# A change to a kernel

A Trainium2 kernel in raw Bass. Each change is traced through the code before it is run; then its result is given, and at the end why.

## The inputs

The reference program's inputs, by name, type and shape:

~~~text
x: float32 [8, 512, 288]
cond_1152: float32 [8, 288]
L0_cond_P: float32 [288, 64]
L0_cond_W: float32 [2016, 288]
L0_cond_b: float32 [2016]
L1_cond_w_adaln: float32 [288, 1728]
L1_cond_b_adaln: float32 [1728]
L1_cond_w_qkv: float32 [288, 864]
L1_cond_b_qkv: float32 [864]
L1_cond_w_proj: float32 [288, 288]
L1_cond_b_proj: float32 [288]
L1_cond_w_gate: float32 [288, 4]
L1_cond_w1: float32 [4, 288, 1152]
L1_cond_b1: float32 [4, 1152]
L1_cond_w2: float32 [4, 1152, 288]
L1_cond_b2: float32 [4, 288]
~~~

## The kernel

This version passes the check below. Parts that the changes do not touch are left out, as marked.

~~~python
from contextlib import ExitStack
import concourse.bass as bass
from concourse import mybir
F32 = mybir.dt.float32
F32R = mybir.dt.float32r
BF16 = mybir.dt.bfloat16
ALU = mybir.AluOpType
ACT = mybir.ActivationFunctionType
AX = mybir.AxisListType
NB, T, C = 8, 512, 288
NT = T // 128
D = 64
CH = 96
NCH = C // CH
NH = 16
HD = C // NH
HP = 7
MT = 5
MROWS = [HP * HD] * 4 + [2 * C - 4 * HP * HD]
NPAIR = 6
KROWS = NPAIR * HD
NPART = 3
SCALE = HD ** -0.5
NE = 4
HID = 1152
HT = HID // 128
# ... lines 27 to 32 stand in the diff
FLAGS_SPREAD, A2_DONE, A3_DONE, A4_DONE, RT_DONE, VT_DONE = range(1, 7)
SKEW_DONE, ROWSUM_DONE, FLAGS_DONE, SCALED_DONE, B2_DONE, H1_DONE, R_DONE, X_DONE = range(1, 9)
UP_DONE, DIAG_DONE = range(1, 3)
def vf_step(piece):
# ... lines 37 to 43 left out
def build(nc, x, condT, P, WT, bU, w_adaln, b_adaln, w_qkv, b_qkv, w_proj, b_proj, w_gate, w1, b1T, w2, b2, out):
# ... lines 45 to 48 left out
    qk_d = nc.dram_tensor("qk_scratch", (2 * NH, NPART, HD, T), BF16).ap()
    xn_d = nc.dram_tensor("xn_scratch", (NB, 128, 5, T), F32).ap()
    with ExitStack() as ctx:
        def sb(name, shape, dt=F32, c=ctx):
            return c.enter_context(nc.sbuf_tensor(name, shape, dt))
        def sem(name):
            return ctx.enter_context(nc.semaphore(name))
        R = [ctx.enter_context(nc.psum_tensor(f"ringR{k}", [128, 512], F32)) for k in range(2)]
        ST = [ctx.enter_context(nc.psum_tensor(f"ringS{k}", [128, 2, 512], F32)) for k in range(2)]
        OB = [ctx.enter_context(nc.psum_tensor(f"bankO{k}", [128, 512], F32)) for k in range(2)]
        bank = [R[0][:], R[1][:], ST[0][:, 0], ST[0][:, 1], ST[1][:, 0], ST[1][:, 1], OB[0][:], OB[1][:]]
# ... lines 60 to 65 stand in the diff
        ab = ctx.enter_context(ExitStack())
        wqh = sb("wqh", [128, 3, 3 * C], F32R, ab)
        wql = sb("wql", [128, 2, 3 * C], F32R, ab)
        wp = sb("wp", [CH, NCH, C], F32, ab)
# ... lines 70 to 73 left out
        bv = sb("bv", [128, C], F32, ab)
# ... lines 75 to 117 left out
        fq = sb("fq", [NB, NSQ], F32, a)
        dg = sb("dg", [NB, NB, NSQ + 1], F32, a)
        fsb = sb("fsb", [D, NB, NSQ + 1], F32, a)
        Gs = sb("Gs", [D, NB, C], F32, a)
# ... lines 122 to 133 stand in the diff
        rstd = sb("rstd", [128, 2, NT], F32, ab)
        xh = sb("xh", [128, NT, XW], F32, ab)
        F = sb("F", [128, 3, T], F32, ab)
        Hh = sb("Hh", [128, 3, T], F32R, ab)
        Hl = sb("Hl", [128, 2, T], F32R, ab)
        Nh = sb("Nh", [128, 3, T], F32R, ab)
        Nl = sb("Nl", [128, 2, T], F32R, ab)
        QF = sb("QF", [128, 2, T], F32, ab)
        prt = sb("prt", [128, 2, NPART, T], BF16, ab)
        mx = sb("mx", [128, NT, NH // NT, NT], F32, ab)
        mr = sb("mr", [128, 16], F32, ab)
        mp = sb("mp", [128, NPART, 16], BF16, ab)
        mTs = sb("mTs", [48, 2, 128], BF16, ab)
        rec = sb("rec", [128, 2, NT, 2], F32, ab)
        o = sb("o", [128, NT, C], F32, ab)
        gat = sb("gat", [128, 2, C], F32, ab)
# ... lines 150 to 152 left out
        yt = sb("yt", [128, 2, C], F32, ab)
# ... lines 154 to 167 left out
        xn = sb("xn", [128, 2, 5, T], F32R)
        gc = sb("gc", [128, 2, C])
        GF = sb("GF", [128, 3, T])
        Gh = sb("Gh", [128, 3, T], F32R)
        Gl = sb("Gl", [128, 3, T], F32R)
        et = sb("et", [128, 4, C])
        names = """const ld_P ld_cond ld_wad ld_misc ld_wq ld_bU
 e_silu s_silu p_mods mods p_gates gates mod_out gate_out p_vf vf_ready vf_out up_in expm_pool expm_ps expm_dve expm_act
 p_sq sq_ready rotm p_rot rot_ready rot_out
 qrE qrD sigma upd a0 V_ready XT_ready p_Y Y_ready p_X p_U U_ready
# ... lines 178 to 190 stand in the diff
        ld_xn = [sem(f"ld_xn{k}") for k in range(2)]
        ld_gc = [sem(f"ld_gc{k}") for k in range(2)]
        yout = sem("y_stored")
        block = ctx.enter_context(nc.Block())
        def fixed(i, n):
            return isinstance(i, int) and i == n
        def parts_stored(i, m):
            return (i * (3 - m % 2) + (m // 2 + 1)) * NPART * 16
        tok = OB[1][:, 0:NT * 2 * VW].rearrange("p (t s d) -> p t s d", t=NT, s=2)
        def m1_bank(t):
            return (ST[0][:, 0, :], ST[0][:, 1, :], ST[1][:, 0, :])[t % 3]
        def m2_bank(t):
            return (R[0][:], R[1][:], OB[0][:], OB[1][:])[t]
        def behind(i, h, n, first):
# ... lines 205 to 210 stand in the diff
            engine.sem_inc(S["apart"], 1)
        def bc(ap, shape):
            return ap.to_broadcast(shape)
        @block.sync
        def _(sp):
# ... lines 216 to 245 left out
            for m in range(MT):
                sp.dma_start(bqk[0:MROWS[m], m:m + 1],
                             b_qkv[m * HP * HD:m * HP * HD + MROWS[m]].rearrange("(p o) -> p o", o=1)).then_inc(S["ld_misc"], 16)
            sp.dma_start(bv[:], b_qkv[2 * C:3 * C].partition_broadcast(128)).then_inc(S["ld_misc"], 16)
# ... lines 250 to 338 left out
            sp.wait_ge(S["x2_2"], NB * NT)
# ... lines 340 to 379 left out
        def _(pool):
            chain = [0]
            def link(ins):
                chain[0] += 1
                ins.then_inc(S["pch"], 1)
                pool.wait_ge(S["pch"], chain[0])
            link(pool.memset(ident[:], 0.0))
            link(pool.affine_select(out=ident[:], in_=ident[:], compare_op=ALU.not_equal, fill=1.0, base=0,
                                    pattern=[[-1, 128]], channel_multiplier=1))
# ... lines 389 to 394 stand in the diff
                                    pattern=[[-1, D]], channel_multiplier=1))
            link(pool.memset(striu[:], 1.0))
            link(pool.affine_select(out=striu[:], in_=striu[:], compare_op=ALU.is_gt, fill=0.0, base=0,
                                    pattern=[[1, D]], channel_multiplier=-1))
# ... lines 399 to 405 left out
            pool.tensor_tensor(sT[:], cT[:], eT[:], ALU.mult).then_inc(S["s_silu"], 1)
            pool.wait_ge(S["up_in"], 16)
            pool.wait_ge(S["ld_bU"], 16)
            pool.tensor_tensor(Ab[:], Ab[:], bc(bUs[:].unsqueeze(1), [D, NB, D]), ALU.add).then_inc(S["expm_pool"], 1)
            pool.wait_ge(S["expm_dve"], FLAGS_DONE)
            pool.tensor_tensor(dg[:], bc(ident[0:NB, 0:NB].unsqueeze(2), [NB, NB, NSQ + 1]),
                               bc(fs[:].unsqueeze(1), [NB, NB, NSQ + 1]), ALU.mult).then_inc(S["expm_pool"], 1)
# ... lines 413 to 418 left out
            link(pool.tensor_tensor(wql[:], wqr[:, 0:2, :], wqh[:, 0:2, :].bitcast(F32), ALU.subtract))
            link(pool.tensor_tensor(wgl[:], wgr[:, 0:2, :], wgh[:, 0:2, :].bitcast(F32), ALU.subtract))
            link(pool.tensor_tensor(wqh[64:96, 2, :], wqr[64:96, 2, :], wqh[64:96, 2, :].bitcast(F32), ALU.subtract))
            pool.tensor_tensor(wgh[64:96, 2, :], wgr[64:96, 2, :], wgh[64:96, 2, :].bitcast(F32), ALU.subtract)\
                .then_inc(S["wq_split"], 1)
            pool.wait_ge(S["sq_ready"], 2 * NSQ)
            pool.tensor_tensor(RT[:], RT[:], bc(ident[0:D, 0:D].unsqueeze(1), [D, NB, D]), ALU.subtract).then_inc(S["rotm"], 1)
            pool.wait_ge(S["rot_out"], 16)
            pool.wait_ge(S["mod_out"], 16)
            pool.wait_ge(S["gate_out"], 16)
# ... lines 429 to 437 stand in the diff
                wait_apart(pool, chain_sem, i + 1)
                pool.tensor_tensor(rstd[:, k], ve[:, k], nhalf[:], ALU.pow).then_inc(out_sem, 1)
            def split_front(i):
                for c in range(3):
                    rows = 128 if c < 2 else STACK
                    wait_apart(pool, S["hF"], i * 3 + c + 1)
                    if c == 0 and not fixed(i, 0):
                        wait_apart(pool, S["v_ps"], i * NT)
                    pool.tensor_copy(Hh[0:rows, c, :], F[0:rows, c, :]).then_inc(S["hHi"], 1)
                pool.wait_ge(S["hHi"], i * 4 + 3)
                pool.tensor_tensor(Hh[32:64, 2, :], F[32:64, 2, :], Hh[32:64, 2, :].bitcast(F32), ALU.subtract)\
                    .then_inc(S["hHi"], 1)
            def last_parts(i, tiles=range(MT)):
                for m in tiles:
                    pool.wait_ge(S["qkm"], i * MT + m + 1)
                    pool.tensor_tensor(prt[0:MROWS[m], m % 2, 2, :], QF[0:MROWS[m], m % 2, :],
                                       prt[0:MROWS[m], m % 2, 1, :], ALU.subtract).then_inc(S["qkl"], 1)
            def split_tail(i):
                for c in range(3):
                    rows = 128 if c < 2 else STACK
                    wait_apart(pool, S["nF"], i * 3 + c + 1)
                    if c == 0 and not fixed(i, 0):
                        pool.wait_ge(S["xn_out"], i * 48)
                        wait_apart(pool, S["gl_ps"], i)
                    pool.tensor_copy(Nh[0:rows, c, :], F[0:rows, c, :]).then_inc(S["nHi"], 1)
                pool.wait_ge(S["nHi"], i * 4 + 3)
# ... lines 464 to 479 stand in the diff
            sequence(0, first=True)
            sequence(1, second=True)
# ... lines 482 to 487 stand in the diff
            pool.wait_ge(S["x2_2"], NB * NT)
            def split_expert(e):
                for t in range(HT):
                    wait_apart(pool, wraw[t], e * 80 + 80)
                    if not (isinstance(e, int) and e == 0):
# ... lines 493 to 498 left out
                    pool.tensor_tensor(w1l[:, t], wr[:, t, 0:2, :], w1h[:, t, 0:2, :].bitcast(F32), ALU.subtract)\
                        .then_inc(S["w_lo"], 1)
                    pool.wait_ge(S["w_lo"], e * (3 * HT) + (3 * t + 1))
                    pool.tensor_tensor(w1h[64:96, t, 2, :], wr[64:96, t, 2, :], w1h[64:96, t, 2, :].bitcast(F32),
                                       ALU.subtract).then_inc(S["w_lo"], 1)
# ... lines 504 to 510 left out
        def _(act):
            act.wait_ge(S["ld_cond"], 16)
            act.activation(eT[:], cT[:], ACT.Exp, scale=-1.0).then_inc(S["e_silu"], 1)
            def side(k):
                for n in range(8):
                    if k == vf_step(3 * n + 2):
                        act.wait_ge(S["p_vf"], n + 1)
                        act.activation(vf[:, n * 512:(n + 1) * 512], bank[2 + n % 2][0:NB, :], ACT.Copy).then_inc(S["vf_ready"], 1)
                if k == MODS_AT[-1]:
                    act.wait_ge(S["p_mods"], 1)
                    for s in range(4):
                        for c, rows in ((slice(0, 2), 128), (slice(2, 3), STACK)):
# ... lines 523 to 525 left out
                            act.activation(dst, src, ACT.Copy, bias=float(s % 2)).then_inc(S["mods"], 1)
                if k in GATES_AT:
                    g = GATES_AT.index(k)
                    act.wait_ge(S["p_gates"], g + 1)
                    act.activation(gts[:, g, :], bank[6 + g][0:NB, 0:C], ACT.Copy).then_inc(S["gates"], 1)
                if k == 22:
                    act.wait_ge(S["expm_ps"], PS_FS)
                    act.activation(fsb[:], bank[4][0:D, 0:NB * (NSQ + 1)].rearrange("p (b t) -> p b t", b=NB),
                                   ACT.Copy).then_inc(S["expm_act"], 1)
# ... lines 535 to 549 left out
            for j in range(D):
                act.wait_ge(S["qrD"], j + 1)
                act.activation(sc[:, 0:1], R[0][0:CH, j:j + 1], ACT.Sqrt).then_inc(S["sigma"], 1)
                side(j)
                if j + 1 < D:
                    act.wait_ge(S["upd"], 3 * j + 1)
                    act.activation(a0m[:, (j + 1) % 2:(j + 1) % 2 + 1], A[:, 0, j + 1:j + 2], ACT.Identity,
                                   scale=maskge[:, j + 1:j + 2]).then_inc(S["a0"], 1)
            act.wait_ge(S["expm_ps"], PS_VT)
            act.activation(VT[:], bank[2][0:D, 0:C], ACT.Copy).then_inc(S["expm_act"], 1)
            act.wait_ge(S["expm_ps"], PS_XT)
            act.activation(XX[:, 1, :], bank[3][0:D, 0:D], ACT.Copy).then_inc(S["XT_ready"], 1)
# ... lines 562 to 565 left out
            for b in range(NB):
                act.wait_ge(S["p_rot"], b + 1)
                act.activation(Gs[:, b, :], bank[b][0:D, 0:C], ACT.Copy).then_inc(S["rot_ready"], 1)
# ... lines 569 to 571 left out
            def xT_out(i):
                for c in range(NCH):
                    act.wait_ge(S["xT_ps"], i * 3 + c + 1)
                    act.activation(xT[:, c, :], R[c % 2][0:CH, :], ACT.Copy).then_inc(S["xT_sb"], 1)
            def z_out(i):
                act.wait_ge(S["z_ps"], i + 1)
                act.activation(zT[:], R[1][0:D, :], ACT.Copy).then_inc(S["z_sb"], 1)
            def hT_out(i, nosplit=False):
                act.wait_ge(S["ld_modf"], i * 16 + 16)
                for c in range(3):
                    rows = 128 if c < 2 else STACK
                    act.wait_ge(S["hT_ps"], i * 3 + c + 1)
                    if c == 0 and not fixed(i, 0):
                        act.wait_ge(S["hHi"], i * 4)
                        act.wait_ge(S["hLo"], i * 2)
                        if not fixed(i, 1):
                            act.wait_ge(S["nHi"], (i - 2) * 4)
                            act.wait_ge(S["nLo"], (i - 2) * 2)
                    act.activation(F[0:rows, c, :], R[c % 2][0:rows, :], ACT.Identity, scale=modf[0:rows, 3 + c:4 + c],
                                   bias=modf[0:rows, c:c + 1]).then_inc(S["hF"], 1)
            def qk_out(i, tiles=range(MT)):
                for m in tiles:
                    rows = MROWS[m]
                    act.wait_ge(S["qk_ps"], i * MT + m + 1)
                    if m >= 2:
                        act.wait_ge(S["qkl"], i * MT + (m - 1))
                        act.wait_ge(parts_out[m % 2], parts_stored(i, m - 2))
                    elif not fixed(i, 0):
                        act.wait_ge(S["qkl"], i * MT)
                        act.wait_ge(parts_out[m % 2], parts_stored(i - 1, 4 - m % 2))
                    src = R[(m + 1) % 2][0:rows, :]
                    act.activation(QF[0:rows, m % 2, :], src, ACT.Identity, bias=bqk[0:rows, m:m + 1]).then_inc(S["qkF"], 1)
                    act.activation(prt[0:rows, m % 2, 0, :], src, ACT.Identity, bias=bqk[0:rows, m:m + 1])\
                        .then_inc(S["qkh"], 1)
            def mT_out(i, q):
                act.wait_ge(S["mT_ps"], i * 4 + q + 1)
                if q >= 2 or not fixed(i, 0):
                    act.wait_ge(m_in[q % 2], (i * 2 + q // 2) * 16)
                act.activation(mTs[:, q % 2, :], R[0][0:48, 0:64].bitcast(BF16), ACT.Copy).then_inc(S["mT_sb"], 1)
            def exps(i, h, k):
# ... lines 612 to 624 stand in the diff
                    act.activation(xT[:, c, :], R[c % 2][0:CH, :], ACT.Copy).then_inc(S["oT_sb"], 1)
            def nT_out(i):
                act.wait_ge(S["ld_modn"], i * 16 + 16)
                for c in range(3):
                    rows = 128 if c < 2 else STACK
                    act.wait_ge(S["nT_ps"], i * 3 + c + 1)
                    if c == 0:
                        act.wait_ge(S["nHi"], i * 4)
                        act.wait_ge(S["nLo"], i * 2)
                        fronts = i + 3 if not isinstance(i, int) else min(i + 3, NB)
                        act.wait_ge(S["hHi"], fronts * 4)
                        act.wait_ge(S["hLo"], fronts * 2)
                    act.activation(F[0:rows, c, :], R[c % 2][0:rows, :], ACT.Identity,
                                   scale=modn[0:rows, 9 + c:10 + c], bias=modn[0:rows, 6 + c:7 + c]).then_inc(S["nF"], 1)
            def gate_exp(i):
                act.wait_ge(S["top"], i + 1)
                act.activation(m12[:, 3, :], m12[:, 2, :], ACT.Exp).then_inc(S["g_exp"], 1)
            def cwT_out(i):
                act.wait_ge(S["cwT_ps"], i + 1)
                act.activation(zT[0:NE, :], R[0][0:NE, :], ACT.Copy).then_inc(S["cwT_sb"], 1)
            def sequence(i, first=False, second=False, last=False):
                for h in range(NH):
                    if h == 4 and not (first or second):
                        cwT_out(i - 2)
                    st, av = behind(i, h, 8, first), behind(i, h, 10, first)
                    if st:
                        exps(*st, 0)
                    if av:
                        av_out(*av)
                    if st:
                        exps(*st, 1)
                    if h % 4 == 0 and (h or not first):
# ... lines 657 to 696 left out
            act.wait_ge(S["x2_2"], NB * NT)
# ... lines 698 to 719 left out
        def _(v):
            chain = [0]
            def link(ins):
                chain[0] += 1
                ins.then_inc(S["dch"], 1)
                v.wait_ge(S["dch"], chain[0])
# ... lines 726 to 814 left out
            v.tensor_scalar(Y[:], VT[:, 0:D], dd[:, 3:4], None, ALU.mult).then_inc(S["Y_ready"], 1)
            for k in range(6):
                v.wait_ge(S["p_Y"], k + 1)
                v.tensor_tensor(Y[:], Y[:], bank[5][0:D, 0:D], ALU.add).then_inc(S["Y_ready"], 1)
            v.wait_ge(S["p_U"], 2)
            pu = bank[6][0:CH, 0:NCH * D].rearrange("p (t d) -> p t d", t=NCH)
            v.tensor_scalar(U[:, 1:NCH, :], pu[:, 1:NCH, :], -1.0, None, ALU.mult).then_inc(S["U_ready"], 1)
            v.scalar_tensor_tensor(U[:, 0, :], pu[:, 0, :], -1.0, ident[0:CH, 0:D], ALU.mult, ALU.add).then_inc(S["U_ready"], 1)
            v.tensor_scalar(UT[:, D:C], bank[7][0:D, D:C], -1.0, None, ALU.mult).then_inc(S["U_ready"], 1)
# ... lines 824 to 826 left out
            v.wait_ge(S["vones"], 2)
            def xrot(i):
                v.wait_ge(S["ld_x"], i * 16 + 16)
                for t in range(NT):
                    v.wait_ge(S["delta_ps"], i * NT + t + 1)
                    v.tensor_tensor(X2[:, i, t, :], R[t % 2][:, 0:C], xin[:, t, :], ALU.add).then_inc(S["xrot"], 1)
# ... lines 833 to 835 left out
                for t in range(NT):
                    wait_apart(v, S["bst"], i * NT + t + 1)
                    v.bn_aggr(mv[:, 0, t, :], st6[:, 0, t, :]).then_inc(S["mvf"], 1)
            def normalise(i, k, ready, done):
                v.wait_ge(ready, i + 1)
                for t in range(NT):
                    v.tensor_scalar(xh[:, t, 0:256], X2[:, i, t, 0:256], mv[:, k, t, 0:1], rstd[:, k, t:t + 1],
                                    ALU.subtract, ALU.mult).then_inc(done, 1)
                    last = X2[:, i, t, 256:C]
                    v.tensor_scalar(xh[:, t, 256:XW].rearrange("p (r n) -> p r n", r=3),
                                    bc(last.unsqueeze(1), [128, 3, 32]), mv[:, k, t, 0:1], rstd[:, k, t:t + 1],
                                    ALU.subtract, ALU.mult).then_inc(done, 1)
            def norm_front(i):
# ... lines 849 to 852 left out
                normalise(i, 0, S["rstd_f"], S["xh_f1"])
            def h_lo(i):
                if not (isinstance(i, int) and i == 0):
                    v.wait_ge(S["v_ps"], i * NT)
                for c in range(2):
                    v.wait_ge(S["hHi"], i * 4 + c + 1)
                    v.tensor_tensor(Hl[:, c, :], F[:, c, :], Hh[:, c, :].bitcast(F32), ALU.subtract).then_inc(S["hLo"], 1)
            def qk_parts(i, tiles=range(MT)):
                for m in tiles:
                    rows, s = MROWS[m], m % 2
                    v.wait_ge(S["qkF"], i * MT + m + 1)
                    v.wait_ge(S["qkh"], i * MT + m + 1)
                    v.tensor_tensor(QF[0:rows, s, :], QF[0:rows, s, :], prt[0:rows, s, 0, :], ALU.subtract)\
                        .then_inc(S["qkr"], 1)
                    v.wait_ge(S["qkr"], i * MT + m + 1)
# ... lines 868 to 877 stand in the diff
                    v.wait_ge(S["s_ps"], i * 64 + (4 * h + t + 1))
                    v.tensor_reduce(mx[:, q, s, t:t + 1], R[t % 2][:], AX.X, ALU.max, negate=True).then_inc(S["smax"], 1)
            def max_parts(i, q):
                v.wait_ge(S["smax"], i * 64 + 16 * (q + 1))
                if q:
                    v.wait_ge(S["mT_ps"], i * 4 + q)
                else:
                    v.wait_ge(S["mT_ps"], i * 4)
                m = mx[:, q].rearrange("p h t -> p (h t)")
                first = i * 16 + 4 * q
                v.tensor_copy(mp[:, 0, :], m).then_inc(S["mparts"], 1)
                v.wait_ge(S["mparts"], first + 1)
                v.tensor_tensor(mr[:], m, mp[:, 0, :], ALU.subtract).then_inc(S["mparts"], 1)
                v.wait_ge(S["mparts"], first + 2)
                v.tensor_copy(mp[:, 1, :], mr[:]).then_inc(S["mparts"], 1)
                v.wait_ge(S["mparts"], first + 3)
                v.tensor_tensor(mp[:, 2, :], mr[:], mp[:, 1, :], ALU.subtract).then_inc(S["mparts"], 1)
            def o_out(i, p):
                v.wait_ge(S["tok_ps"], i * NH + 2 * p + 2)
                src = tok
                v.reciprocal(rec[:, p % 2], src[:, :, :, HD]).then_inc(S["orec"], 1)
                v.wait_ge(S["orec"], i * 8 + p + 1)
                if p == 0:
                    v.wait_ge(S["oT_ps"], i * 3)
                v.tensor_tensor(o[:, :, 2 * p * HD:2 * (p + 1) * HD].rearrange("p t (s d) -> p t s d", s=2),
                                src[:, :, :, 0:HD], bc(rec[:, p % 2].unsqueeze(3), [128, NT, 2, HD]), ALU.mult)\
                    .then_inc(S["o_sb"], 1)
            def x2_attn(i):
                v.wait_ge(S["ld_gat"], i * 16 + 16)
                for pair in range(2):
                    two, base = (2 * pair, 2 * pair + 1), i * 8 + 4 * pair
                    for t in two:
                        v.wait_ge(S["proj_ps"], i * NT + t + 1)
                        v.tensor_tensor(yt[:, t % 2, :], R[t % 2][:, 0:C], bp[:], ALU.add).then_inc(S["yg"], 1)
                    for t in two:
                        v.wait_ge(S["yg"], base + (t % 2 + 1))
                        v.tensor_tensor(yt[:, t % 2, :], yt[:, t % 2, :], gat[:, 0, :], ALU.mult).then_inc(S["yg"], 1)
                    for t in two:
                        v.wait_ge(S["yg"], base + (t % 2 + 3))
                        v.tensor_tensor(X2[:, i, t, :], X2[:, i, t, :], yt[:, t % 2, :], ALU.add).then_inc(S["x2_1"], 1)
                    for t in two:
                        wait_apart(v, S["x2_1"], i * NT + t + 1)
                        v.bn_stats(st6[:, 1, t, :], X2[:, i, t, :]).then_inc(S["bst2"], 1)
                for t in range(NT):
                    wait_apart(v, S["bst2"], i * NT + t + 1)
                    v.bn_aggr(mv[:, 1, t, :], st6[:, 1, t, :]).then_inc(S["mvn"], 1)
            def norm_tail(i):
                v.wait_ge(S["nT_ps"], i * 3)
                fronts = i + 3 if not isinstance(i, int) else min(i + 3, NB)
                v.wait_ge(S["hT_ps"], fronts * 3)
                normalise(i, 1, S["rstd_n"], S["xh_n"])
            def n_lo(i):
                for c in range(2):
                    v.wait_ge(S["nHi"], i * 4 + c + 1)
                    v.tensor_tensor(Nl[:, c, :], F[:, c, :], Nh[:, c, :].bitcast(F32), ALU.subtract).then_inc(S["nLo"], 1)
            def seq(base, per):
                n = [0]
                def step(ins):
                    n[0] += 1
                    ins.then_inc(S["lgc"], 1)
                    v.wait_ge(S["lgc"], base * per + n[0])
# ... lines 939 to 947 left out
            def top2(i):
# ... lines 949 to 958 left out
                v.tensor_tensor(m12[:, 2, :], m12[:, 1, :], m12[:, 0, :], ALU.subtract).then_inc(S["top"], 1)
                assert n[0] == NLG
            def weights(i):
                v.wait_ge(S["g_exp"], i + 1)
                w = S["cw_ready"]
                v.tensor_scalar(m12[:, 0, :], m12[:, 3, :], 1.0, None, ALU.add).then_inc(w, 1)
# ... lines 965 to 967 left out
                v.tensor_tensor(k2[:], k2[:], bc(m12[:, 3, :].unsqueeze(2), [128, NT, NE]), ALU.mult).then_inc(w, 1)
                v.wait_ge(w, i * 6 + 3)
                v.tensor_tensor(k1[:], k1[:], k2[:], ALU.add).then_inc(w, 1)
                v.wait_ge(w, i * 6 + 4)
                v.tensor_tensor(cw[:, i], k1[:], bc(m12[:, 1, :].unsqueeze(2), [128, NT, NE]), ALU.mult).then_inc(w, 1)
                v.tensor_tensor(lg[:], k1[:], bc(m12[:, 1, :].unsqueeze(2), [128, NT, NE]), ALU.mult).then_inc(w, 1)
            def b2_add(i):
                for t in range(NT):
                    v.wait_ge(S["b2_ps"], i * NT + t + 1)
                    v.tensor_tensor(yt[:, t % 2, :], R[(t + 1) % 2][:, 0:C], gat[:, 1, :], ALU.mult).then_inc(S["b2g"], 1)
                    v.wait_ge(S["b2g"], i * NT + t + 1)
                    v.tensor_tensor(X2[:, i, t, :], X2[:, i, t, :], yt[:, t % 2, :], ALU.add).then_inc(S["x2_2"], 1)
            def sequence(i, first=False, second=False, last=False):
# ... lines 981 to 986 stand in the diff
                    if h in (12, 14):
                        o_out(i, (h - 12) // 2)
                    if h % 2 == 0 and h <= 10 and not first:
                        o_out(i - 1, h // 2 + 2)
                    if h == 2 and not (first or second):
# ... lines 992 to 1000 left out
                    if h in QK_AT and not last:
                        qk_parts(i + 1, QK_AT[h])
                    if h == 13 and not first:
                        x2_attn(i - 1)
                    if h == 14 and not first:
                        norm_tail(i - 1)
                    if h == 15 and not first:
# ... lines 1008 to 1011 left out
            qk_parts(0)
            sequence(0, first=True)
            sequence(1, second=True)
# ... lines 1015 to 1022 stand in the diff
                    b2_add(NB - 2)
            x2_attn(NB - 1)
            norm_tail(NB - 1)
            n_lo(NB - 1)
            top2(NB - 1)
            weights(NB - 1)
            b2_add(NB - 1)
            v.wait_ge(S["x2_2"], NB * NT)
            v.wait_ge(S["xn_out"], NB * 48)
            def group(e, pair, u, later):
                b, g = pair * 2 + u, pair * 2 + (e * NB + u)
                for t in range(HT):
# ... lines 1035 to 1037 left out
                    v.tensor_tensor(Gl[:, t % 3, :], GF[:, t % 3, :], Gh[:, t % 3, :].bitcast(F32), ALU.subtract)\
                        .then_inc(S["glo"], 1)
                v.wait_ge(S["m2_ps"], (g + 1) * HT)
                v.wait_ge(ld_gc[u], (e * (NB // 2) + pair + 1) * 16)
                for t in range(NT):
                    if later:
                        v.wait_ge(S["acc"], (g - 1) * NT + (t + 1))
                    v.scalar_tensor_tensor(et[:, t, :], m2_bank(t)[:, 0:C], cw[:, b, t, e:e + 1], gc[:, u, :],
                                           ALU.mult, ALU.mult).then_inc(S["eg"], 1)
                for t in range(NT):
                    v.wait_ge(S["eg"], g * NT + (t + 1))
                    v.tensor_tensor(X2[:, b, t, :], X2[:, b, t, :], et[:, t, :], ALU.add).then_inc(S["acc"], 1)
# ... lines 1050 to 1059 left out
        def _(pe):
            mm = pe.matmul
# ... lines 1062 to 1166 left out
            for k in range(6):
# ... lines 1168 to 1170 left out
                if k < 5:
                    mm(bank[4][0:D, 0:D], XX[:, 1, :], XX[:, 0, :], start=True, stop=True)
                    mm(bank[4][0:D, D:2 * D], XX[:, 0, :], XX[:, 1, :], start=True, stop=True).then_inc(S["p_X"], 1)
# ... lines 1174 to 1177 left out
            mm(bank[7][0:D, 0:C], Y[:], VT[:], start=True, stop=True).then_inc(S["p_U"], 1)
            pe.wait_ge(S["U_ready"], 4)
            pe.wait_ge(S["rotm"], 1)
            for b in range(NB):
                mm(bank[b][0:D, 0:C], RT[:, b, :], UT[:], start=True, stop=True).then_inc(S["p_rot"], 1)
# ... lines 1183 to 1186 left out
            def ring(k, done, value):
                if read[k % 2] is not None:
                    pe.wait_ge(*read[k % 2])
                read[k % 2] = (done, value)
                return R[k % 2]
# ... lines 1192 to 1215 left out
            def f_delta(i):
                pe.wait_ge(S["z_sb"], i + 1)
                pe.wait_ge(S["ld_rot"], i * 16 + 16)
                for t in range(NT):
                    r = ring(t, S["xrot"], i * NT + t + 1)
                    mm(r[:, 0:C], zT[:, t * 128:(t + 1) * 128], rot[:], start=True, stop=True).then_inc(S["delta_ps"], 1)
# ... lines 1222 to 1224 left out
            def f_qk(i, tiles=range(MT)):
                pe.wait_ge(S["hHi"], i * 4 + 4)
                pe.wait_ge(S["hLo"], i * 2 + 2)
                for m in tiles:
                    rows = MROWS[m]
                    cols = slice(m * HP * HD, m * HP * HD + rows)
                    r = ring(m + 1, S["qkh"], i * MT + m + 1)
                    split_mm(r[0:rows, :],
                             (lambda c: wqh[0:128 if c < 2 else STACK, c, cols], lambda c: wql[:, c, cols]),
                             (lambda c: Hh[0:128 if c < 2 else STACK, c, :], lambda c: Hl[:, c, :]), 512)\
                        .then_inc(S["qk_ps"], 1)
# ... lines 1236 to 1242 stand in the diff
                        .then_inc(S["v_ps"], 1)
            def m_scores(i, h, t):
                r = ring(t, S["smax"], i * 64 + (4 * h + t + 1))
                mm(r[:], Qs[0:KROWS, h, t * 128:(t + 1) * 128], Ks[0:KROWS, h, :], start=True, stop=True)\
                    .then_inc(S["s_ps"], 1)
            def m_shifted(i, h, k):
                if h % 4 == 0 and k == 0:
                    pe.wait_ge(m_in[h // 4 % 2], (i * 2 + (h // 8 + 1)) * 16)
                if h or not fixed(i, 0):
                    pe.wait_ge(S["expd"], i * 32 + (2 * h - 1 + k))
                for n in range(2):
                    kt = 2 * k + n
                    last = mm(ST[k][:, n, :], Ks[0:KROWS + NPART, h, kt * 128:(kt + 1) * 128], Qs[0:KROWS + NPART, h, :],
                              start=True, stop=True)
# ... lines 1257 to 1268 stand in the diff
                if h % 2 == 0 and (p or not fixed(i, 0)):
# ... lines 1270 to 1276 stand in the diff
                r = ring(0, S["mT_sb"], i * 4 + q + 1)
                pe.sem_inc(S["apart"], 1)
                pe.transpose(r[0:48, 0:64].bitcast(BF16), mp[:].rearrange("p k n -> p (k n)"), identb[:])\
                    .then_inc(S["mT_ps"], 1)
            def t_oT(i):
                pe.wait_ge(S["o_sb"], i * 8 + 8)
                transposed(i, o, CH, S["oT_ps"], S["oT_sb"])
            def t_proj(i):
                pe.wait_ge(S["oT_sb"], i * 3 + 3)
                for t in range(NT):
                    r = ring(t, S["yg"], i * 8 + (4 * (t // 2) + t % 2 + 1))
                    for c in range(NCH):
                        last = mm(r[:, 0:C], xT[:, c, t * 128:(t + 1) * 128], wp[:, c, :], start=(c == 0), stop=(c == NCH - 1))
                    last.then_inc(S["proj_ps"], 1)
# ... lines 1291 to 1293 left out
            def t_gate(i):
                pe.wait_ge(S["nHi"], i * 4 + 4)
                pe.wait_ge(S["nLo"], i * 2 + 2)
                r = ring(0, S["lgc"], i * 20 + 1)
                for t in range(NT):
                    tok = slice(t * 128, (t + 1) * 128)
# ... lines 1300 to 1303 left out
            def t_cwT(i):
                pe.wait_ge(S["cw_ready"], i * 6 + 6)
                r = ring(0, S["cwT_sb"], i + 1)
                for t in range(NT):
                    last = pe.transpose(r[0:NE, t * 128:(t + 1) * 128], lg[:, t, :], ident[:])
                last.then_inc(S["cwT_ps"], 1)
            def t_b2(i):
                pe.wait_ge(S["cwT_sb"], i + 1)
                for t in range(NT):
                    r = ring(t + 1, S["b2g"], i * NT + t + 1)
                    mm(r[:, 0:C], zT[0:NE, t * 128:(t + 1) * 128], b2s[:], start=True, stop=True).then_inc(S["b2_ps"], 1)
            def sequence(i, first=False, second=False, last=False):
                for h in range(NH):
                    st, av, tk = (behind(i, h, n, first) for n in (8, 10, 11))
                    if h % 4 == 0:
                        pe.wait_ge(qin[h // 4], (i + 1) * 144)
# ... lines 1320 to 1333 stand in the diff
                    if st:
                        m_shifted(*st, 1)
                    m_scores(i, h, 3)
                    if h % 4 == 0 and (h or not first):
                        m_mT(*quad_before(i, h))
                    if h == 2 and not (first or second):
# ... lines 1340 to 1396 left out
            def group(e, pair, u, later):
# ... lines 1398 to 1407 left out
                def combine(t):
# ... lines 1409 to 1411 left out
                    for m in range(NT):
                        tok = slice(m * 128, (m + 1) * 128)
# ... lines 1414 to 1456 left out
~~~

## The check

Each version is built for the chip and then run in the instruction-level simulator with its race detector on. The run must end, and the outputs must be finite and agree with the reference within bounds. A version can fail by a data race, a semaphore race, a deadlock, NaN or inf, wrong values, a read of memory that it has not written, or a refusal by the build. The simulator fills memory that was never written with NaN and refuses most reads of bytes that still belong to an earlier tile. The race detector takes semaphore waits and drains, with what follows from them, as order. Queue order serves between TensorE's matmuls and transposes, except in the row-tile case below; on another engine it does not order a compute instruction's write after an earlier compute instruction's read, whatever the distance. It also counts as data races, when nothing orders them, two engines on one PSUM bank and 32-partition quadrant, reads included; two matmuls from different row tiles of one tiling mode into one bank and quadrant; and two Pool instructions in which different Q7 cores both read or both write the same 16 partitions, the cores being counted from each operand's start partition. A wait on an engine's compute instruction covers its earlier compute instructions. Most reads of SBUF or PSUM bytes last written under another tensor's name are refused, padding included.

## Change 1, to the kernel above

~~~diff
--- before.py
+++ after.py
@@ -27,6 +27,7 @@
 STACK = 96
 XW = 256 + STACK
 VW = 20
+VS = VW + HD
 NSQ = 16
 NG = NE * NB
 PS_UPT, PS_RST, PS_FS, PS_A2, PS_A3, PS_A4, PS_H1, PS_H2, PS_RT, PS_S, PS_VT, PS_XT = range(1, 13)
@@ -60,6 +61,7 @@
         ident = sb("ident", [128, 128])
         identb = sb("identb", [128, 128], BF16)
         ones = sb("ones", [128, 128])
+        join = sb("join", [VS, VW])
         nhalf = sb("nhalf", [128, 4])
         X2 = sb("X2", [128, NB, NT, C])
         cw = sb("cw", [128, NB, NT, NE])
@@ -122,12 +124,14 @@
         a.close()
         Qs = sb("Qs", [128, NH, T], BF16, ab)
         Ks = sb("Ks", [128, NH, T], BF16, ab)
-        PT = sb("PT", [128, 2, NT, T], F32, ab)
-        Va = sb("Va", [128, NT, NH, VW], F32, ab)
+        Ph = sb("Ph", [128, 2, NT, T], F32R, ab)
+        Pl = sb("Pl", [128, 2, NT, T], F32R, ab)
+        PF = sb("PF", [128, 2, 2, T], F32, ab)
+        Vs = sb("Vs", [128, NT, NH, VS], F32R, ab)
         xin = sb("xin", [128, NT, C], F32, ab)
         xT = sb("xT", [CH, NCH, T], F32, ab)
         zT = sb("zT", [D, T], F32, ab)
-        oTh = sb("oTh", [VW, T], F32, ab)
+        oTh = sb("oTh", [VS, T], F32, ab)
         st6 = sb("st6", [128, 2, NT, 6], F32, ab)
         mv = sb("mv", [128, 2, NT, 2], F32, ab)
         ve = sb("ve", [128, 2, NT], F32, ab)
@@ -178,13 +182,14 @@
  wq_split dch pch
  kones vones ld_x ld_rot ld_modf ld_modn ld_gat
  xT_ps xT_sb z_ps z_sb delta_ps xrot bst mvf var_eps rstd_f xh_f1 hT_ps hF hHi hLo
- qk_ps qkF qkh qkr qkm qkl v_ps v_sb s_ps smax mparts mT_ps mT_sb st_ps expd av_ps avT tok_ps orec o_sb oT_ps oT_sb proj_ps yg x2_1
+ qk_ps qkF qkh qkr qkm qkl v_ps v_sb s_ps smax mparts mT_ps mT_sb st_ps exph expd av_ps avT tok_ps orec o_sb oT_ps oT_sb proj_ps yg x2_1
  bst2 mvn var_eps2 rstd_n xh_n nT_ps nF nHi nLo xn_out
  gl_ps lgc top g_exp cw_ready cwT_ps cwT_sb b2_ps b2g x2_2
  ld_b1 w_free w_hi w_lo m1_ps gelu ghi glo m2_ps eg acc apart""".split()
         S = {n: sem(n) for n in names}
         qin = [sem(f"qk_in_quad{k}") for k in range(4)]
         wraw = [sem(f"w_raw{t}") for t in range(HT)]
+        plo = [sem(f"low_half{k}") for k in range(2)]
         ld_wt = [sem(f"ld_wt{k}") for k in range(4)]
         parts_out = [sem(f"parts_out{k}") for k in range(2)]
         m_in = [sem(f"max_in{k}") for k in range(2)]
@@ -205,6 +210,11 @@
             return (i, h - n) if h >= n else None if first else (i - 1, h - n + NH)
         def quad_before(i, h):
             return (i, h // 4 - 1) if h else (i - 1, 3)
+        def low_half(engine, i, h, k):
+            engine.wait_ge(S["exph"], i * 32 + (2 * h + k + 1))
+            engine.wait_ge(S["expd"], i * 32 + (2 * h + k + 1))
+            engine.tensor_tensor(Pl[:, h % 2, 2 * k:2 * k + 2, :], PF[:, k], Ph[:, h % 2, 2 * k:2 * k + 2, :].bitcast(F32), ALU.subtract)\
+                .then_inc(plo[k], 1)
         QK_AT = {12: (0, 1), 13: (2,), 14: (3, 4)}
         def wait_apart(engine, sem, value):
             engine.wait_ge(sem, value)
@@ -389,6 +399,10 @@
             link(pool.tensor_copy(identb[:], ident[:]))
             link(pool.memset(ones[:], 1.0))
             link(pool.memset(nhalf[:], -0.5))
+            link(pool.memset(join[:], 0.0))
+            for base in (0, -VW):
+                link(pool.affine_select(out=join[:], in_=join[:], compare_op=ALU.not_equal, fill=1.0, base=base,
+                                        pattern=[[-1, VW]], channel_multiplier=1))
             link(pool.memset(modt[:], 0.0))
             link(pool.memset(maskge[:], 1.0))
             link(pool.affine_select(out=maskge[:], in_=maskge[:], compare_op=ALU.is_ge, fill=0.0, base=0,
@@ -429,9 +443,9 @@
             pool.wait_ge(S["p_rot"], NB)
             pool.memset(Ks[96:128], 1.0).then_inc(S["kones"], 1)
             pool.wait_ge(S["kones"], 1)
-            pool.memset(Va[:, :, :, HD:HD + 1], 1.0).then_inc(S["vones"], 1)
+            pool.tensor_copy(Vs[:, :, :, HD], ones[:, 0:NT * NH].rearrange("p (t h) -> p t h", t=NT)).then_inc(S["vones"], 1)
             pool.wait_ge(S["vones"], 1)
-            pool.memset(Va[:, :, :, HD + 1:VW], 0.0).then_inc(S["vones"], 1)
+            pool.tensor_scalar(Vs[:, :, :, HD + 1], ones[:, 0:NT * NH].rearrange("p (t h) -> p t h", t=NT), 0.0, None, ALU.mult).then_inc(S["vones"], 1)
             def eps_pow(i, k, mean_sem, out_sem, chain_sem):
                 wait_apart(pool, mean_sem, i * NT + NT)
                 pool.tensor_scalar(ve[:, k], mv[:, k, :, 1], 1.0, 1e-6, ALU.mult, ALU.add).then_inc(chain_sem, 1)
@@ -464,16 +478,19 @@
                 pool.tensor_tensor(Nh[32:64, 2, :], F[32:64, 2, :], Nh[32:64, 2, :].bitcast(F32), ALU.subtract)\
                     .then_inc(S["nHi"], 1)
             def sequence(i, first=False, second=False, last=False):
-                if not last:
-                    eps_pow(i + 1, 0, S["mvf"], S["rstd_f"], S["var_eps"])
-                    split_front(i + 1)
-                    last_parts(i + 1, (0, 1, 2))
-                if not first:
-                    eps_pow(i - 1, 1, S["mvn"], S["rstd_n"], S["var_eps2"])
-                if not last:
-                    last_parts(i + 1, (3, 4))
-                if not first:
-                    split_tail(i - 1)
+                for h in range(NH):
+                    if st := behind(i, h, 8, first):
+                        low_half(pool, *st, 0)
+                    if h == 10 and not last:
+                        eps_pow(i + 1, 0, S["mvf"], S["rstd_f"], S["var_eps"])
+                    if h == 11 and not last:
+                        split_front(i + 1)
+                    if h in QK_AT and not last:
+                        last_parts(i + 1, QK_AT[h])
+                    if h == 13 and not first:
+                        eps_pow(i - 1, 1, S["mvn"], S["rstd_n"], S["var_eps2"])
+                    if h == 15 and not first:
+                        split_tail(i - 1)
             eps_pow(0, 0, S["mvf"], S["rstd_f"], S["var_eps"])
             split_front(0)
             last_parts(0)
@@ -482,6 +499,8 @@
             with pool.Fori(2, NB - 1) as i:
                 sequence(i)
             sequence(NB - 1, last=True)
+            for h in range(8, NH):
+                low_half(pool, NB - 1, h, 0)
             eps_pow(NB - 1, 1, S["mvn"], S["rstd_n"], S["var_eps2"])
             split_tail(NB - 1)
             pool.wait_ge(S["xn_out"], NB * 48)
@@ -612,13 +631,16 @@
                 act.wait_ge(S["st_ps"], i * 32 + (2 * h + k + 1))
                 if h >= 2 or not fixed(i, 0):
                     act.wait_ge(S["av_ps"], i * 32 + (2 * (h - 2) + k + 1))
-                act.activation(PT[:, h % 2, 2 * k:2 * k + 2, :], ST[k][:], ACT.Exp, scale=SCALE)\
+                act.activation(Ph[:, h % 2, 2 * k:2 * k + 2, :], ST[k][:], ACT.Exp, scale=SCALE).then_inc(S["exph"], 1)
+                if h or not fixed(i, 0):
+                    act.wait_ge(plo[k], i * NH + h)
+                act.activation(PF[:, k], ST[k][:], ACT.Exp, scale=SCALE)\
                     .then_inc(S["expd"], 1)
             def av_out(i, h):
                 act.wait_ge(S["av_ps"], i * 32 + (2 * h + 2))
                 if h or not fixed(i, 0):
                     act.wait_ge(S["tok_ps"], i * NH + h)
-                act.activation(oTh[:], OB[0][0:VW, :], ACT.Copy).then_inc(S["avT"], 1)
+                act.activation(oTh[:], OB[0][0:VS, :], ACT.Copy).then_inc(S["avT"], 1)
             def oT_out(i):
                 for c in range(NCH):
                     act.wait_ge(S["oT_ps"], i * 3 + c + 1)
@@ -868,10 +890,19 @@
                     v.tensor_copy(prt[0:rows, s, 1, :], QF[0:rows, s, :]).then_inc(S["qkm"], 1)
             def v_out(i):
                 v.wait_ge(S["av_ps"], i * 32)
-                for t in range(NT):
-                    v.wait_ge(S["v_ps"], i * NT + t + 1)
-                    v.tensor_tensor(Va[:, t, :, 0:HD], R[t % 2][:, 0:C].rearrange("p (h d) -> p h d", h=NH),
-                                    bv[:].rearrange("p (h d) -> p h d", h=NH), ALU.add).then_inc(S["v_sb"], 1)
+                for pair in range(2):
+                    two, base = (2 * pair, 2 * pair + 1), i * 12 + 6 * pair
+                    for t in two:
+                        v.wait_ge(S["v_ps"], i * NT + t + 1)
+                        v.tensor_tensor(yt[:, t % 2, :], R[t % 2][:, 0:C], bv[:], ALU.add).then_inc(S["v_sb"], 1)
+                    for t in two:
+                        v.wait_ge(S["v_sb"], base + (t % 2 + 1))
+                        v.tensor_copy(Vs[:, t, :, 0:HD], yt[:, t % 2, :].rearrange("p (h d) -> p h d", h=NH))\
+                            .then_inc(S["v_sb"], 1)
+                    for t in two:
+                        v.wait_ge(S["v_sb"], base + (t % 2 + 3))
+                        v.tensor_tensor(Vs[:, t, :, VW:VS], yt[:, t % 2, :].rearrange("p (h d) -> p h d", h=NH),
+                                        Vs[:, t, :, 0:HD].bitcast(F32), ALU.subtract).then_inc(S["v_sb"], 1)
             def maxima(i, h):
                 q, s = h // 4, h % 4
                 for t in range(NT):
@@ -981,6 +1012,8 @@
                 for h in range(NH):
                     if h == 4 and not (first or second):
                         b2_add(i - 2)
+                    if lo := behind(i, h, 9, first):
+                        low_half(v, *lo, 1)
                     maxima(i, h)
                     if h % 4 == 3:
                         max_parts(i, h // 4)
@@ -1015,8 +1048,12 @@
             with v.Fori(2, NB - 1) as i:
                 sequence(i)
             sequence(NB - 1, last=True)
+            low_half(v, NB - 1, 7, 1)
             for p in range(2, 8):
                 o_out(NB - 1, p)
+                for h in (2 * p + 4, 2 * p + 5):
+                    if h < NH:
+                        low_half(v, NB - 1, h, 1)
                 if p == 3:
                     top2(NB - 2)
                     weights(NB - 2)
@@ -1236,7 +1273,7 @@
             def m_v(i):
                 for t in range(NT):
                     tok = slice(t * 128, (t + 1) * 128)
-                    r = ring(t, S["v_sb"], i * NT + t + 1)
+                    r = ring(t, S["v_sb"], i * 12 + (6 * (t // 2) + t % 2 + 1))
                     split_mm(r[:, 0:C],
                              (lambda c: Hh[0:128 if c < 2 else STACK, c, tok], lambda c: Hl[:, c, tok]),
                              (lambda c: wqh[0:128 if c < 2 else STACK, c, 2 * C:3 * C], lambda c: wql[:, c, 2 * C:3 * C]), C)\
@@ -1257,12 +1294,15 @@
                 last.then_inc(S["st_ps"], 1)
             def m_av(i, h, k):
                 if h == 0 and k == 0:
-                    pe.wait_ge(S["v_sb"], i * NT + NT)
+                    pe.wait_ge(S["v_sb"], i * 12 + 12)
                 if k == 0 and (h or not fixed(i, 0)):
                     pe.wait_ge(S["avT"], i * NH + h)
-                pe.wait_ge(S["expd"], i * 32 + (2 * h + k + 1))
-                for kt in (2 * k, 2 * k + 1):
-                    last = mm(OB[0][0:VW, :], Va[:, kt, h, :], PT[:, h % 2, kt, :], start=(kt == 0), stop=(kt == NT - 1))
+                pe.wait_ge(plo[k], i * NH + (h + 1))
+                high = [lambda kt: mm(OB[0][0:VS, :], Vs[:, kt, h, :], Ph[:, h % 2, kt, :], start=(kt == 0), stop=(kt == NT - 1))]
+                low = [lambda kt: mm(OB[0][0:VW, :], Vs[:, kt, h, 0:VW], Pl[:, h % 2, kt, :], start=False, stop=False)]
+                for product in (high + low if k == 0 else low + high):
+                    for kt in (2 * k, 2 * k + 1):
+                        last = product(kt)
                 last.then_inc(S["av_ps"], 1)
             def m_tok(i, h):
                 p = h // 2
@@ -1270,7 +1310,7 @@
                     pe.wait_ge(S["o_sb"], i * 8 + p)
                 wait_apart(pe, S["avT"], i * NH + (h + 1))
                 for t in range(NT):
-                    last = pe.transpose(tok[:, t, h % 2, :], oTh[:, t * 128:(t + 1) * 128], ident[0:VW, 0:VW])
+                    last = mm(tok[:, t, h % 2, :], oTh[:, t * 128:(t + 1) * 128], join[:], start=True, stop=True)
                 last.then_inc(S["tok_ps"], 1)
             def m_mT(i, q):
                 pe.wait_ge(S["mparts"], i * 16 + 4 * q + 4)
@@ -1320,14 +1360,14 @@
                     if h == 4 and not (first or second):
                         t_cwT(i - 2)
                         t_b2(i - 2)
-                    if tk:
-                        m_tok(*tk)
                     if av:
                         m_av(*av, 0)
                     m_scores(i, h, 0)
                     if st:
                         m_shifted(*st, 0)
                     m_scores(i, h, 1)
+                    if tk:
+                        m_tok(*tk)
                     if av:
                         m_av(*av, 1)
                     m_scores(i, h, 2)
~~~

### Trace

1. The diff in order.
   - Constants: `VS = VW + HD` = 38.
   - SBUF: adds `join` [38,20]. `PT` becomes `Ph`, `Pl` and `PF`, `Va` becomes `Vs`, and `oTh` gets 38 rows.
   - Semaphores: `exph` and `plo[0..1]`.
   - Helper `low_half`: writes `Pl`.
   - Pool: builds `join` and the `Vs` columns 18 and 19; its `sequence` becomes a loop over `h`; a tail runs heads 8..15.
   - Scalar: `exps` writes `Ph` and `PF`; `av_out` copies 38 rows.
   - Vector: `v_out` goes through `yt` with 12 `v_sb` increments; `low_half(...,1)` is added with its tail.
   - TensorE: `m_v` ring value, `m_av` with high and low products, `m_tok` as a matmul with `join`, and `m_tok` moved later.

2. Space. `PT` was 16384 B. `Ph` and `Pl` are 16384 each and `PF` is 8192. `Va` was 5120 and `Vs` is 9728. With `join` the growth is 29264 B. The printed tiles alive with `ab` come to:
   - `ident`, `identb`, `ones`, `join`, `nhalf`: 1376
   - `X2` 36864, `cw` 512
   - weights and `bv`: 10368+6912+3456+1152
   - `Qs` and `Ks`: 32768
   - `Ph`, `Pl`, `PF`, `Vs`: 50688
   - `xin`, `xT`, `zT`, `oTh`: 14848
   - small statistics: 320
   - `xh` 5632, `F` to `Nl` 26624, `QF` 4096, `prt` 6144
   - `mx` to `rec`: 992
   - `o`, `gat`, `yt`: 9216

   The sum is 211968. The Trainium skill's SBUF page gives about 208 KiB usable (212992) after a 16 KiB scratch for Pool-queue descriptors, out of 224 KiB (229376). `bp`, `rot` and `b2s` are read but their allocation lines are left out. At one full row of 1152 B each the sum would be 215424, above 212992 and below 229376. The size of the scratch this build reserves is not printed. The risk of a refusal stays open and is serious, but no printed line settles it.

3. `join`. `base=0` puts 1 where p = n. `base=-VW` puts 1 where p = n + 20. Rows 20..37 therefore add into columns 0..17. Column 18 takes only row 18, the denominator. Each Pool step goes through `link`. The arithmetic is right.

4. `Vs` contents. Column 18 is one and column 19 is `ones * 0`, both written before Vector's `wait_ge(S["vones"], 2)`. Columns 0..17 and 20..37 come from `v_out`. The 38 stationary columns are all written.

5. `m_av` accumulation. For k=0: high kt 0 (start), high kt 1, low kt 0, low kt 1. For k=1: low 2, low 3, high 2, high 3 (stop). High writes rows 0..37, so its start clears quadrants 0 and 1 of `OB[0]`. Low writes rows 0..19 of quadrant 0, where the bits are already set, and adds. Both use K=128, so no second row tile appears. `av_ps` still rises by 2 per head.

6. `P` hand-offs. Head 0, k=0: `exph` 1, then `expd` 1, then `low_half` raises `plo[0]` to 1, and `m_av` waits for 1. Head 5, k=1, i=2: `exph` and `expd` are awaited at 76, and `plo[1]` is awaited at 38 by `m_av`. Does a new `PF[:, k]` overwrite an unread one? `wait_ge(plo[k], i * NH + h)` needs every earlier low half. Does `Pl[:, h%2]` overwrite a slot still in use? `low_half` waits on `exph` of this head, which followed `av_ps` of head h-2. Both close.

7. Deadlock. Vector at step s runs `low_half` for head s-9, whose exponentials Scalar issues at step s-1. Those need `plo[1]` of head s-10, run at Vector step s-1 before its `maxima`. TensorE's `m_av(s-10, 1)` needs the same one. Pool's k=0 half at step s follows the Scalar `exps(...,0)` of the same step. The tails cover heads 8..15 on Pool, and head 7 then 8..15 on Vector (p=2..5). Counts end at 128 for each `plo`. No cycle appears in the printed lines.

8. `m_tok`. `tok[:, t, h % 2, :]` is 20 columns, each a single start/stop matmul, so clearing bits in `OB[1]` harms nothing. `wait_apart` on `avT` covers the 38 rows of `oTh`. For later heads, `av_out` waits `tok_ps` before overwriting `oTh`.

9. `v_out` ring. Per image `v_sb` rises 12: pair 0 adds 1,2 as 3,4 copies and 5,6 subtractions follow; pair 1 gives 7..12. The ring values for t=0..3 are i*12 + 1, 2, 7, 8, each the bank-reading add. `m_av` waits i*12+12. The PSUM side is right.

10. `v_out` and `yt`, image 0. Vector issues:
    - add to `yt[:,0]` (1) and `yt[:,1]` (2)
    - copy reading `yt[:,0]` (3) and `yt[:,1]` (4)
    - wait 3, subtraction reading `yt[:,0]` (5)
    - wait 4, subtraction reading `yt[:,1]` (6)
    - then for t=2, `v.wait_ge(S["v_ps"], 3)` and the add that writes `yt[:,0]`.

    Does anything make that write follow subtraction 5? The last wait on Vector's own work was `v_sb` 4. `v_ps` 3 comes from TensorE's third V matmul, whose `ring(2, ...)` waits only for `v_sb` 1, the previous reader of `R[0]`. That reaches the first add, not subtraction 5. For t=3 the matmul waits `v_sb` 2, so the write to `yt[:,1]` is not tied to subtraction 6 either. The check gives Vector queue order no force for a write after an earlier read.

11. Comparison with other users of `yt`. In `x2_attn` the second pair follows `wait_apart(v, S["x2_1"], ...)`, which covers the last reads. In `b2_add`, t=1's `b2g` wait covers t=0's addition before t=2 writes. `v_out` has no such wait between pairs. For i=3 the values are 41 and 42 for the unawaited subtractions, with `v_ps` 15 depending on `v_sb` 37, so the gap repeats for every image.

12. Weighing. The numbers and accumulation hold. The `yt` write-after-read is unordered on every schedule from the first `v_out(0)`, and it is fully in printed code. A refusal for space would come before it, but depends on lines left out and on the scratch reserved. The forecast is a data race on `yt` inside `v_out`.

Verdict before the run: it fails with a data race (chance of passing: 6 in 100).

### Result

The version was refused by the build.

~~~text
AssertionError: ran out of SBUF while allocating tensor gat (dt.float32[128, 2, 288]); need 2304B, have 2240B (base=227104, top=229344)
  line 1494, in kernel: build(nc, *args, y)
  line 153, in build: gat = sb("gat", [128, 2, C], F32, ab)
  line 54, in sb: return c.enter_context(nc.sbuf_tensor(name, shape, dt))
~~~

## Trying a fix

The message is about space: `gat` needs 2304 B and gets 2240, from base 227104 to top 229344. Step 2 left this open. The change adds 29264 B ahead of `gat`; its largest addition is `Pl`, 16384 B, which holds two heads. The shortfall is 64 B at `gat`, but `yt` needs 2304 B after it, and the left-out tiles likely more. One slot of `Pl` saves 8192 B. `low_half` must then wait on `av_ps` for the previous head's product. At lag 8 Pool would wait for TensorE's next step, so it takes lag 9, as Vector does. In the tail, head 11 before `weights(NB - 2)` could wait behind `t_cwT`, so the heads there move back by one. Step 10's unordered write of `yt` in `v_out` is mended too: each pair must follow the previous pair's subtractions.

~~~diff
--- before.py
+++ after.py
@@ -126,5 +126,5 @@
         Ks = sb("Ks", [128, NH, T], BF16, ab)
         Ph = sb("Ph", [128, 2, NT, T], F32R, ab)
-        Pl = sb("Pl", [128, 2, NT, T], F32R, ab)
+        Pl = sb("Pl", [128, NT, T], F32R, ab)
         PF = sb("PF", [128, 2, 2, T], F32, ab)
         Vs = sb("Vs", [128, NT, NH, VS], F32R, ab)
@@ -214,5 +214,7 @@
             engine.wait_ge(S["exph"], i * 32 + (2 * h + k + 1))
             engine.wait_ge(S["expd"], i * 32 + (2 * h + k + 1))
-            engine.tensor_tensor(Pl[:, h % 2, 2 * k:2 * k + 2, :], PF[:, k], Ph[:, h % 2, 2 * k:2 * k + 2, :].bitcast(F32), ALU.subtract)\
+            if h or not fixed(i, 0):
+                engine.wait_ge(S["av_ps"], i * 32 + (2 * h + k - 1))
+            engine.tensor_tensor(Pl[:, 2 * k:2 * k + 2, :], PF[:, k], Ph[:, h % 2, 2 * k:2 * k + 2, :].bitcast(F32), ALU.subtract)\
                 .then_inc(plo[k], 1)
         QK_AT = {12: (0, 1), 13: (2,), 14: (3, 4)}
@@ -480,5 +482,5 @@
             def sequence(i, first=False, second=False, last=False):
                 for h in range(NH):
-                    if st := behind(i, h, 8, first):
+                    if st := behind(i, h, 9, first):
                         low_half(pool, *st, 0)
                     if h == 10 and not last:
@@ -500,5 +502,5 @@
                 sequence(i)
             sequence(NB - 1, last=True)
-            for h in range(8, NH):
+            for h in range(7, NH):
                 low_half(pool, NB - 1, h, 0)
             eps_pow(NB - 1, 1, S["mvn"], S["rstd_n"], S["var_eps2"])
@@ -893,4 +895,5 @@
                 for pair in range(2):
                     two, base = (2 * pair, 2 * pair + 1), i * 12 + 6 * pair
+                    v.wait_ge(S["v_sb"], base)
                     for t in two:
                         v.wait_ge(S["v_ps"], i * NT + t + 1)
@@ -1049,8 +1052,7 @@
                 sequence(i)
             sequence(NB - 1, last=True)
-            low_half(v, NB - 1, 7, 1)
             for p in range(2, 8):
                 o_out(NB - 1, p)
-                for h in (2 * p + 4, 2 * p + 5):
+                for h in (2 * p + 3, 2 * p + 4):
                     if h < NH:
                         low_half(v, NB - 1, h, 1)
@@ -1300,5 +1302,5 @@
                 pe.wait_ge(plo[k], i * NH + (h + 1))
                 high = [lambda kt: mm(OB[0][0:VS, :], Vs[:, kt, h, :], Ph[:, h % 2, kt, :], start=(kt == 0), stop=(kt == NT - 1))]
-                low = [lambda kt: mm(OB[0][0:VW, :], Vs[:, kt, h, 0:VW], Pl[:, h % 2, kt, :], start=False, stop=False)]
+                low = [lambda kt: mm(OB[0][0:VW, :], Vs[:, kt, h, 0:VW], Pl[:, kt, :], start=False, stop=False)]
                 for product in (high + low if k == 0 else low + high):
                     for kt in (2 * k, 2 * k + 1):
~~~

The base of `gat` falls to 218912, which leaves 10432 B; `gat` and `yt` take 4608, so 5824 B remain for left-out tiles. Each `Pl` write follows the `av_ps` count of its previous reader, and `v_sb` at `base` orders the pairs on `yt`. The main risk is a deadlock: Scalar's `exps(..., 0)` now waits for Pool's half of the same step, and left-out lines place `hT_out` and TensorE's tail. Passing is likelier than not. Chance of passing: 66 in 100.

The patched version failed with a data race.

~~~text
RaceCondition: Serialization hazard (Pool instruction with Q7 core 0 reading SBUF partitions 32-47 then Pool instruction with Q7 core 2 reading SBUF partitions 32-47): the earlier instruction is Pool instruction #86 and engine Pool is only synchronized with Pool instructions through #85 when the current instruction issues; two Q7 cores both reading, or both writing, the same 16 SBUF partitions at the same time can corrupt data and hang the Pool engine (seen on trn2 hardware). Make the Pool engine wait for the earlier instruction's completion before it issues the current one.
Earlier instruction:
I-1337 :  PL TensorTensor wait:S[hHi]>=7 out=[dt.float32r@Hh_set+50176:[[1536, 32], [1, 512]]] in=[dt.float32@F_set+50176:[[1536, 32], [1, 512]], dt.float32@Hh_set+50176:[[1536, 32], [1, 512]]] op=AluOpType.subtract  update:S[hHi]++1
Current instruction:
[cut]
~~~

### A second try, on top of the first

The run shows the first fault gone: the build found room, and the simulator ran. Another fault that the refusal hid now shows; the current instruction is cut from the message. Pool instruction #86 waits for `hHi` 7, so it is the subtraction on `Hh[32:64, 2, :]` in `split_front(1)`. Its operands start at partition 32, so Q7 core 0 reads 32-47. An operand that starts at 0 gives those partitions to core 2. Before the change `last_parts` came next, and its `qkm` followed `f_qk`, which waits for `hHi` 8. Now `low_half` at step 12 likely comes next, and its waits on `exph`, `expd` and `av_ps` do not cover #86. Pool has to wait for that subtraction. `split_tail` has the same slip on `nHi` before the next `low_half`, so both helpers end with a wait.

~~~diff
--- before.py
+++ after.py
@@ -464,4 +464,5 @@
                 pool.tensor_tensor(Hh[32:64, 2, :], F[32:64, 2, :], Hh[32:64, 2, :].bitcast(F32), ALU.subtract)\
                     .then_inc(S["hHi"], 1)
+                pool.wait_ge(S["hHi"], i * 4 + 4)
             def last_parts(i, tiles=range(MT)):
                 for m in tiles:
@@ -480,4 +481,5 @@
                 pool.tensor_tensor(Nh[32:64, 2, :], F[32:64, 2, :], Nh[32:64, 2, :].bitcast(F32), ALU.subtract)\
                     .then_inc(S["nHi"], 1)
+                pool.wait_ge(S["nHi"], i * 4 + 4)
             def sequence(i, first=False, second=False, last=False):
                 for h in range(NH):
~~~

Each image raises `hHi` and `nHi` by 4, so a wait for `i * 4 + 4` ends exactly when Pool's own subtraction has completed, and the next `low_half` follows it. Pool waits only for an instruction already issued, so the wait cannot deadlock by itself. The remaining risk lies later in the run: the order of left-out steps in the loop and the tails, where lag 9 or the single `Pl` slot could still deadlock or race. Chance of passing: 72 in 100.

The patched version passed the check.

The pass bears out the space repair and the `hHi` wait, which cure the two reported faults; the patched version was not run on a chip. No run reported a race at the `nHi` wait, and left-out lines may already order that pair. `Pl` keeps one slot, so a head's low half no longer overlaps the previous head's product from the same half. Moving the tail's heads back one rests on a guess at TensorE's left-out tail lines. No run tested that hunk or the `yt` wait alone.

## Why change 1 failed

The deciding rule is capacity per partition: every SBUF tile alive together must fit beside what the build reserves, and the build stops at the first tile that does not. The kernel fitted before because one `PT` held the exponentials and `Va` was narrower than `Vs`.

The refusal hid a second rule, given by the check: different Q7 cores, counted from each operand's start partition, may not both read, or both write, the same 16 partitions in two Pool instructions that nothing orders.

On a chip. The build refuses this version, so no program exists and nothing reaches a chip.

The trace in hindsight. Step 2 named the risk that decided the run but weighed it too lightly. With the 16 KiB scratch taken off, its sum left about 1,000 B free. `x2_attn` adds `bp[:]` to `R[t % 2][:, 0:C]`, so `bp` likely has 288 fp32 columns, 1152 B, live beside `gat` and `yt`. That gives 213120, above 212992. The trace reached 215424 itself and set it against 229376, though no printed line shows the scratch absent. That sum adds only three unprinted tiles, while `bqk`, `modf` and `modn` are read too. The printed tiles ahead of `gat` come to 207360 B, so the message's base of 227104 holds 19744 B more; the message does not say how much of that is scratch, left-out tiles or padding. Step 12 then ranked a race above a refusal that would come first.

Steps 6 and 7 follow the new `low_half` on Pool through counts and cycles, but not its neighbours: at step 12 of the loop it comes between the partition-32 subtraction of `split_front` and `last_parts`, whose wait had ordered the two.

Steps 10 and 11 name a further fault that holds by the check's write-after-read rule. The patched version waits for `v_sb` at `base`, 6 for image 0, before the second pair, but no run reported this race.

Step 7's "No cycle appears" leaves open the tails, whose TensorE and Scalar lines are left out.

To carry over. When a change splits a large SBUF tile into several, add the live tiles in bytes against the budget with the 16 KiB scratch taken off. Size tiles whose allocation is not printed from the operands they are used with, and rank an overrun ahead of any race, since the build comes first. When an instruction moves between two others on Pool, compare start partitions and check which wait now orders them.
